# A change to a kernel

A Trainium2 kernel in raw Bass for eight cores. Each change is traced through the code before it is run; then its result is given, and at the end why.

## The inputs

From the reference program:

~~~python
kernel_name = 'mk_recurrent_d1_jaxref_2048_70be0d'
~~~

The reference program's inputs, by name, type and shape, before any split over the cores:

~~~text
L0_attn_x: float32 [4, 4096, 2048]
L0_attn_wq_down: float32 [1536, 2048]
L0_attn_wq_up: float32 [2048, 1536]
L0_attn_wq_rope: float32 [1024, 1536]
L0_attn_q_norm_w: float32 [1536]
L0_attn_wkv_down: float32 [512, 2048]
L0_attn_kv_norm_w: float32 [512]
L0_attn_wkv_up: float32 [4096, 512]
L0_attn_wk_rope: float32 [64, 2048]
L0_attn_wo: float32 [2048, 2048]
L0_ffn_gate_w: float32 [5632, 2048]
L0_ffn_up_w: float32 [5632, 2048]
L0_ffn_down_w: float32 [2048, 5632]
L0_ffn_gate_s: float32 [5632]
L0_ffn_up_s: float32 [5632]
L0_ffn_down_s: float32 [2048]
~~~

## The kernel

This version passes the check below. Parts that the changes do not touch are left out, as marked.

~~~python
import collections
import math
import numpy as np
import ml_dtypes
from contextlib import ExitStack
import concourse.bass as bass
import concourse.mybir as mybir
from concourse.bass_utils import run_bass_kernel_spmd
F32 = mybir.dt.float32
BF16 = mybir.dt.bfloat16
AF = mybir.ActivationFunctionType
ALU = mybir.AluOpType
AX = mybir.AxisListType
BF = ml_dtypes.bfloat16
B_, S, D = 4, 4096, 2048
NH, DN, DR, DV = 16, 128, 64, 128
QR, KVR, INTER = 1536, 512, 5632
NDC = D // 128
NRQ = QR // 128
NRKV = KVR // 128
# ... lines 21 to 23 left out
EPS_LN, EPS_RMS = 1e-5, 1e-6
NEG = -1.0e30
THETA = 10000.0
OWN = S // 2
# ... lines 28 to 40 left out
def _prep(inputs):
# ... lines 42 to 45 left out
    ev, od = list(range(0, DR, 2)), list(range(1, DR, 2))
    w["wkr"] = _tiles(a(inputs["L0_attn_wk_rope"])[ev + od + od + ev].T, 128, 128)
    wqr = a(inputs["L0_attn_wq_rope"])
    perm = [h * DR + d for hg in range(4) for z in (ev, od) for h in range(4 * hg, 4 * hg + 4) for d in z]
    w["wqr"] = _tiles(wqr[perm].T, 128, 256)
# ... lines 51 to 87 left out
class Gate:
    def __init__(self, e):
        self.e = e
        self.passed = {}
    def wait_ge(self, sem, n):
        if n > self.passed.get(sem.name, 0):
            self.e.wait_ge(sem, n)
            self.passed[sem.name] = n
class Tally:
    def __init__(self, sem, step=1):
        self.sem, self.step, self.n = sem, step, 0
    def up(self, ins):
        ins.then_inc(self.sem, self.step)
        self.n += self.step
        return self.n
def rank(keys):
    return {k: i + 1 for i, k in enumerate(keys)}
def r3(ap2d, nchunks):
    return ap2d.rearrange("p (a f) -> p a f", a=nchunks)
LAG = 6
NP, NPT = 4, 8
BORDER = [15, 0, 14, 1, 13, 2, 12, 3, 11, 4, 10, 5, 9, 6, 8, 7]
CSEQ = [0, 4, 1, 5, 2, 6, 3, 7]
ENGINES = 5
IORD = [i + z * NHC for i in range(NHC) for z in range(2)]
A11, A12, A22, S1, S2, S3, S4 = range(7)
def build():
# ... lines 115 to 117 left out
    xk_d = dt("xk", [S, D], F32, ein)
    csk_d = dt("csk", [128, S], F32, ein)
    csq_d = dt("csq", [256, OWN], F32, ein)
    mask_d = dt("mask", [128, 256], BF16, ein)
    wqd_d = dt("wqd", [128, NDC * QR], F32, ein)
    wkvd_d = dt("wkvd", [128, NDC * KVR], F32, ein)
    wkr_d = dt("wkr", [128, NDC * 128], F32, ein)
    wqr_d = dt("wqr", [4 * 128, NRQ * 256], F32, ein)
    wup_d = dt("wup", [NH * 128, 20 * 128], F32, ein)
# ... lines 127 to 130 left out
    qnw_d = dt("qnw", [128, NRQ], F32, ein)
    kvnw_d = dt("kvnw", [128, NRKV], F32, ein)
# ... lines 133 to 135 left out
    i16_d = dt("ident16", [128, 128], BF16, ein)
    i32_d = dt("ident32", [128, 128], F32, ein)
    out_d = dt("out", [OWN, D], F32, "ExternalOutput")
    xnscr = dt("xnscr", [4 * 128, NDC * 512], BF16, "Internal")
    kvscr = dt("kvscr", [8 * 128, NRKV * 512], BF16, "Internal")
    qpscr = dt("qpscr", [8 * 128, OWN], BF16, "Internal")
    oscr = dt("oscr", [8 * 128, NH * 256], BF16, "Internal")
    qscr = dt("qscr", [NH * 128, OWN], BF16, "Internal")
# ... lines 144 to 146 left out
    with ExitStack() as gctx:
        sbt = lambda n, sh, d: gctx.enter_context(nc.sbuf_tensor(n, sh, d))
        sem = lambda n: gctx.enter_context(nc.semaphore(n))
        sems = lambda n, k: [sem(f"{n}{i}") for i in range(k)]
        i16 = sbt("i16", [128, 128], BF16)
        i32 = sbt("i32", [128, 128], F32)
        ones = sbt("ones", [128, 128], F32)
        mask = sbt("mask_s", [128, 256], BF16)
        scq = sbt("scq", [128, NB], F32)
        stage_done = sem("stage_done")
        blk = gctx.enter_context(nc.Block())
# ... lines 158 to 174 stand in the diff
            ln = [sb(f"ln{i}", [128, 6], F32) for i in range(2)]
            sq = [sb(f"sq{i}", [128, 512], F32) for i in range(2)]
            acck = sb("acck", [128, 512], F32)
            accq = sb("accq", [128, 512], F32)
            cs = [sb(f"cs{i}", [128, 512], F32) for i in range(2)]
            dg = sb("dg", [128, 512], F32)
            rb = sb("rb", [128, 512], F32)
            rt = [sb(f"rt{i}", [64, 512], F32) for i in range(2)]
            kvst = sb("kvst", [128, NRKV * 512], BF16)
# ... lines 184 to 284 stand in the diff
                        g.wait_ge(sq_done, SQ[(n,) + job])
                        g.wait_ge(add_done, ADD[(n,) + job] - 1)
                        e.tensor_tensor(acc[:], acc[:], sq[job[1] % 2][:], ALU.add).then_inc(add_done, 1)
                    elif ev_[0] == "ka":
                        n = ev_[1]
# ... lines 290 to 300 stand in the diff
                g.wait_ge(xn_out[0], 16 * 2)
                g.wait_ge(xn_out[1], 16 * 2)
                g.wait_ge(add_done, len(ADD))
                e.nop().then_inc(stage_done, 1)
            @blk.tensor
# ... lines 306 to 316 stand in the diff
                            g.wait_ge(kvw_in[job[1]], 16)
# ... lines 318 to 349 stand in the diff
                e.nop().then_inc(stage_done, 1)
            @blk.vector
            def a_vec(e):
                g = Gate(e)
                chain = Tally(a_chain)
                def newton(cols, out_ap, mul):
                    u, w, r0, t2 = (c_[:] for c_ in cols)
                    e.wait_ge(a_chain, chain.up(e.tensor_tensor(t2, r0, r0, ALU.mult)))
                    e.wait_ge(a_chain, chain.up(e.tensor_tensor(t2, t2, u, ALU.mult)))
# ... lines 359 to 373 stand in the diff
                                                                    ALU.add, ALU.bypass)))
# ... lines 375 to 381 stand in the diff
                                                                           ALU.mult, ALU.mult)))
                        e.wait_ge(a_chain, chain.up(e.tensor_scalar(c_(3), c_(3), -0.5, 1.5, ALU.mult, ALU.add)))
                        e.wait_ge(a_chain, chain.up(e.tensor_tensor(c_(4), c_(2), c_(3), ALU.mult)))
# ... lines 385 to 396 stand in the diff
                        elif job[0] == "kr":
                            w_ = cs[n % 2]
                            g.wait_ge(job_done, JOB[(n,) + job])
                            g.wait_ge(cs_in[n % 2], 16 * (n // 2 + 1))
# ... lines 401 to 478 stand in the diff
                        if r == 0:
                            dst = acck if nm == "kv" else accq
                            past = ("kc", n - 1) if nm == "kv" else ("qc", n - 2)
                            g.wait_ge(sum_done, SUM.get(past, 0))
                        else:
                            dst = sq[r % 2]
                            g.wait_ge(add_done, SQP[(n,) + job])
                        g.wait_ge(job_done, JOB[(n,) + job])
                        e.activation(dst[:], bank(n, job)[:], AF.Square).then_inc(sq_done, 1)
                    elif ev_[0] in ("kc", "qc"):
# ... lines 489 to 505 stand in the diff
        hd0 = kctx.enter_context(nc.sbuf_tensor("hd0", [128, HW], BF16))
        cctx = gctx.enter_context(ExitStack())
        sbc = lambda n, sh, d: cctx.enter_context(nc.sbuf_tensor(n, sh, d))
        kk, vv, qn, qp = [None] * 2, [None] * 2, [None] * 2, [None] * 2
        gw, uw = [None] * 2, [None] * 2
        def head_tiles(i):
# ... lines 512 to 514 left out
            qn[i] = hd[:, S + 32 * VS:S + 32 * VS + OWN]
            qp[i] = hd[:, S + 32 * VS + OWN:HW]
            gw[i] = sbc(f"gw{i}", [128, D], BF16)
            uw[i] = sbc(f"uw{i}", [128, D], BF16)
        head_tiles(0)
        pads_set, hd_in, gu_in = sem("pads_set"), sems("hd_in", 2), sems("gu_in", 2)
        with ExitStack() as ctx:
            sb = lambda n, sh, d: ctx.enter_context(nc.sbuf_tensor(n, sh, d))
# ... lines 523 to 530 stand in the diff
            qst = [sb(f"qst{z}", [128, 512], BF16) for z in range(2)]
            stg = [sb(f"stg{k}", [128, 1024], BF16) for k in range(6)]
# ... lines 533 to 540 stand in the diff
                      ("v", 0), ("v", 2), ("v", 4), ("v", 6)]
            NPC = len(PIECES)
            def copied(g, m):
                if m >= 0:
                    g.wait_ge(act_copy if m % 2 == 0 else dve_copy, m // 2 + 1)
            def landing(m):
# ... lines 547 to 550 left out
                return r3(stv[k - 6][:], 8)[:, :, 0:128], r3(src[:], 8)
            def load_head(e, h, k):
# ... lines 553 to 556 left out
                elif k < 6:
                    z = k - 4
                    row = ((h // 4) * 2 + z) * 128 + 32 * (h % 4)
                    d, r = qp[i][z * 32:(z + 1) * 32, :], qpscr[row:row + 32, :]
                elif k < 14:
# ... lines 562 to 573 left out
                    e.dma_start(out=uw[i % 2][:, c], in_=up_d[r0:r0 + 128, c]).then_inc(gu_in[i % 2], 16)
            @blk.sync
            def r_sync(e):
                g = Gate(e)
# ... lines 578 to 584 stand in the diff
                        rows = slice(h * 128, (h + 1) * 128)
                        if kind == "q":
                            dst, src = qscr[rows, c * 512:(c + 2) * 512], stg[k]
                        elif kind == "k":
# ... lines 589 to 591 left out
                        e.dma_start(out=dst, in_=src[:]).then_inc(st_out[k], 16)
                        if k == 5:
                            for z in range(2):
                                row = ((h // 4) * 2 + z) * 128
                                g.wait_ge(rot_out, 2 * h + z + 1)
                                e.dma_start(out=qpscr[row:row + 128, (h % 4) * 512:(h % 4 + 1) * 512],
                                            in_=qst[z][:]).then_inc(qp_out[z], 16)
                for k in range(NPC):
# ... lines 600 to 615 stand in the diff
                g.wait_ge(pads_set, 1)
                for h in range(NH):
                    for z in range(2):
                        g.wait_ge(qp_out[z], 16 * h)
# ... lines 620 to 622 left out
                    e.tensor_tensor(qst[1][:], rp[2][:], rp[3][:], ALU.add).then_inc(rot_out, 1)
                    g.wait_ge(rot_out, 2 * h + 2)
                    if 1 <= h < NH - 1:
                        g.wait_ge(piece_mm, h * NPC)
                        e.dma_start(out=wup[(h + 1) % 2][:], in_=wup_d[(h + 1) * 128:(h + 2) * 128, :]).then_inc(
                            wup_in[(h + 1) % 2], 16)
                    if h == NH - 3:
                        for k in range(NPC):
                            g.wait_ge(st_out[k], 16)
# ... lines 632 to 635 left out
                g.wait_ge(wup_in[0], 16 * 8)
                g.wait_ge(wup_in[1], 16 * 8)
                e.nop().then_inc(stage_done, 1)
# ... lines 639 to 645 stand in the diff
                    g.wait_ge(rot_set, 4 * h)
                    for z in range(2):
                        for r in range(NRQ):
                            mm = e.matmul(ps_r[z][:], wqr[hg][:, r * 256 + z * 128:r * 256 + (z + 1) * 128],
                                          qraw[:, r * OWN + c0 * 512:r * OWN + (c0 + 1) * 512],
                                          start=(r == 0), stop=(r == NRQ - 1))
                        mm.then_inc(rot_mm, 1)
                    W = wup[h % 2]
                    g.wait_ge(wup_in[h % 2], 16 * (h // 2 + 1))
                    for k, (kind, cc) in enumerate(PIECES):
                        m = h * NPC + k
                        copied(g, m - 3)
                        for z in range(2):
# ... lines 659 to 665 stand in the diff
                                                  qraw[:, r * OWN + c * 512:r * OWN + (c + 1) * 512],
                                                  start=(r == 0), stop=(r == NRQ - 1))
                            elif kind == "k":
                                for r in range(NRKV):
                                    mm = e.matmul(bk, W[:, r * 128:(r + 1) * 128],
                                                  kvcn[:, r * S + c * 512:r * S + (c + 1) * 512],
                                                  start=(r == 0), stop=(r == NRKV - 1))
                            else:
                                for u in range(4):
                                    for r in range(NRKV):
                                        k0 = r * S + (c * 4 + u) * 128
                                        mm = e.matmul(bk[:, u * 128:(u + 1) * 128], kvcn[:, k0:k0 + 128],
                                                      W[:, (4 + r) * 128:(5 + r) * 128],
                                                      start=(r == 0), stop=(r == NRKV - 1))
                        mm.then_inc(piece_mm, 1)
                g.wait_ge(rot_mm, 2 * NH)
                g.wait_ge(piece_mm, NPC * NH)
                e.nop().then_inc(stage_done, 1)
            @blk.vector
            def r_vec(e):
                g = Gate(e)
                e.wait_ge(stage_done, ENGINES)
# ... lines 688 to 690 left out
                g.wait_ge(csq_in, 32)
                for h in range(NH):
# ... lines 693 to 697 left out
                    e.tensor_tensor(rp[0][:], E[:], cc, ALU.mult).then_inc(rot_set, 1)
                    e.tensor_tensor(rp[3][:], E[:], ss, ALU.mult).then_inc(rot_set, 1)
                    g.wait_ge(rot_mm, 2 * h + 2)
                    e.tensor_tensor(rp[1][:], O[:], ss, ALU.mult).then_inc(rot_set, 1)
                    e.tensor_tensor(rp[2][:], O[:], cc, ALU.mult).then_inc(rot_set, 1)
# ... lines 703 to 733 left out
        b11 = [dctx.enter_context(nc.sbuf_tensor(f"b11_{k}", [128, (PIECE[k][1] - PIECE[k][0]) * 512], BF16, side="right"))
               for k in range(3)]
# ... lines 736 to 740 left out
        with ExitStack() as ctx:
            head_tiles(1)
            sb = lambda n, sh, d: ctx.enter_context(nc.sbuf_tensor(n, sh, d))
            ps = lambda n, sh, d: ctx.enter_context(nc.psum_tensor(n, sh, d))
# ... lines 745 to 772 left out
            UNITS = []
# ... lines 774 to 784 left out
            def product_time(n):
                _, i, s_, ns, _ = UNITS[n]
                w = width(i, s_, ns)
                return 4 * w + 2 * (w // 128) * 129 + (256 if s_ == ns - 1 else 0)
            def steps():
                total = sum(product_time(n) for n in range(NU))
                lead = 4 * product_time(0)
                ev, done, halves = [], 0, 0
                parts, later = collections.deque(("gu", 1, k) for k in range(GU_PARTS)), collections.defaultdict(list)
                end = NU + LAG
                for n in range(end + 8):
# ... lines 796 to 798 left out
                    if LAG <= n < end:
                        m = n - LAG
                        ev += [("PV", m), ("merge", m)]
                        row = UNITS[m][4]
# ... lines 803 to 847 left out
            def b_sync(e):
                g = Gate(e)
                e.wait_ge(stage_done, 2 * ENGINES)
                for ev_ in EVC:
                    if ev_[0] == "S":
                        n = ev_[1]
                        h, i, s_, ns, _ = UNITS[n]
# ... lines 855 to 868 left out
            def b_gp(e):
# ... lines 870 to 904 left out
                for ev_ in EVC:
                    if ev_[0] == "norm":
                        row = ev_[1]
# ... lines 908 to 946 left out
            def b_tensor(e):
                g = Gate(e)
                e.wait_ge(stage_done, 2 * ENGINES)
                for ev_ in EVC:
                    if ev_[0] == "S":
                        n = ev_[1]
                        h, i, s_, ns, _ = UNITS[n]
# ... lines 954 to 959 left out
                        P = r3(ps_s[n % 2][:], 2)
# ... lines 961 to 966 left out
                        for z in range(2):
                            mm = e.matmul(P[:, z, 0:w], qp[h % 2][:, qs], kro[:, ks[z]],
# ... lines 969 to 1098 left out
        with ExitStack() as ctx:
            sb = lambda n, sh, d: ctx.enter_context(nc.sbuf_tensor(n, sh, d))
# ... lines 1101 to 1104 left out
            NA = 5
# ... lines 1106 to 1121 left out
            RIGHT = {"P1": b11, "P2": b21, "P3": b22, "P4": b21, "P5": b11, "P6": b11, "P7": b12}
# ... lines 1123 to 1134 left out
            CHUNKS = list(CHUNK)
# ... lines 1136 to 1411 left out
~~~

## The check

Each version is built for the chip and then run in the instruction-level simulator with its race detector on. The run must end, and the outputs must be finite and agree with the reference within bounds. A version can fail by a data race, a semaphore race, a deadlock, NaN or inf, wrong values, a read of memory that it has not written, or a refusal by the build. The simulator fills memory that was never written with NaN and refuses most reads of bytes that still belong to an earlier tile. The race detector takes semaphore waits and drains, with what follows from them, as order. Queue order serves between TensorE's matmuls and transposes, except in the row-tile case below; on another engine it does not order a compute instruction's write after an earlier compute instruction's read, whatever the distance. It also counts as data races, when nothing orders them, two engines on one PSUM bank and 32-partition quadrant, reads included; two matmuls from different row tiles of one tiling mode into one bank and quadrant; and two Pool instructions in which different Q7 cores both read or both write the same 16 partitions, the cores being counted from each operand's start partition. A wait on an engine's compute instruction covers its earlier compute instructions. Most reads of SBUF or PSUM bytes last written under another tensor's name are refused, padding included.

## Change 1, to the kernel above

~~~diff
--- before.py
+++ after.py
@@ -158,17 +158,27 @@
         kctx = gctx.enter_context(ExitStack())
         kro = kctx.enter_context(nc.sbuf_tensor("kro", [128, S], BF16))
         rctx = gctx.enter_context(ExitStack())
-        qraw = rctx.enter_context(nc.sbuf_tensor("qraw", [128, NRQ * OWN], BF16, side="right"))
+        right = lambda c, n, sh, d: c.enter_context(nc.sbuf_tensor(n, sh, d, side="right"))
+        qraw = right(rctx, "qraw", [128, NRQ * OWN], BF16)
+        with ExitStack() as xctx:
+            xb = [right(xctx, f"xb{i}", [128, D], F32) for i in range(2)]
+        wqr0 = right(rctx, "wqr0", [128, NRQ * 256], BF16)
+        wup0 = right(rctx, "wup0", [128, 20 * 128], BF16)
+        pad = right(rctx, "pad", [128, 2 * D * 2 - NRQ * 256 - 20 * 128], BF16)
+        wqr_in, wup_in = sems("r_wqr_in", 4), sems("r_wup_in", 2)
         with ExitStack() as ctx:
             sb = lambda n, sh, d: ctx.enter_context(nc.sbuf_tensor(n, sh, d))
             ps = lambda n, sh, d: ctx.enter_context(nc.psum_tensor(n, sh, d))
-            wqd = sb("wqd_s", [128, NDC * QR], BF16)
+            with ExitStack() as ectx:
+                xb += [ectx.enter_context(nc.sbuf_tensor(f"xb{i}", [128, D], F32)) for i in (2, 3)]
+                xn_early = [ectx.enter_context(nc.sbuf_tensor(f"xn{i}", [128, D], BF16)) for i in (2, 3)]
+            wqd = [None, None] + [sb(f"wqd{z}", [128, 3 * D], BF16) for z in (2, 3)]
+            wqd[0:2] = [sb(f"wqd{z}", [128, 3 * D], BF16) for z in (0, 1)]
             wkvd = sb("wkvd_s", [128, NDC * KVR], BF16)
             wkr = sb("wkr_s", [128, NDC * 128], BF16)
             qnw = sb("qnw_s", [128, NRQ], F32)
             kvnw = sb("kvnw_s", [128, NRKV], F32)
-            xb = [sb(f"xb{i}", [128, D], F32) for i in range(2)]
-            xn = [sb(f"xn{i}", [128, D], BF16) for i in range(2)]
+            xn = [sb(f"xn{i}", [128, D], BF16) for i in range(2)] + xn_early
             xt = [sb(f"xt{i}", [128, NDC * 512], BF16) for i in range(2)]
             st6 = [sb(f"st6_{i}", [128, 24], F32) for i in range(2)]
             mv = [sb(f"mv{i}", [128, 2], F32) for i in range(2)]
@@ -184,101 +194,129 @@
             sk = [sb(f"sk{i}", [128, 4], F32) for i in range(4)]
             sqc = [sb(f"sqc{i}", [128, 4], F32) for i in range(4)]
             ps_kv = [ps(f"ps_kv{i}", [128, 512], F32) for i in range(4)]
-            ps_mm = [ps(f"ps_mm{i}", [128, 512], F32) for i in range(3)]
-            ps_st = ps("ps_st", [128, 512], F32)
-            ident_in, nw_in, kvw_in, krw_in, qw_in = sem("a_ident_in"), sem("a_nw_in"), sems("a_kvw_in", 4), sem("a_krw_in"), sems("a_qw_in", 4)
-            x_in, xt_in, cs_in = sems("a_x_in", 2), sems("a_xt_in", 8), sems("a_cs_in", 2)
+            with ExitStack() as tctx:
+                ps_t = [tctx.enter_context(nc.psum_tensor(f"ps_t{i}", [128, 1024], BF16)) for i in range(4)]
+            ps_mm = [ps(f"ps_mm{i}", [128, 512], F32) for i in range(4)]
+            i16_in, consts_in = sem("a_i16_in"), sem("a_consts_in")
+            kvw_in, krw_in, qw_in = sems("a_kvw_in", 4), sem("a_krw_in"), sems("a_qw_in", 4)
+            x_in, cs_in = sems("a_x_in", 4), sems("a_cs_in", 2)
             xn_out, kv_out = sems("a_xn_out", 2), sem("a_kv_out")
             job_done, sum_done, bc_done = sem("a_job_done"), sem("a_sum_done"), sem("a_bc_done")
             ln_root, xn_done, sq_done = sem("a_ln_root"), sem("a_xn_done"), sem("a_sq_done")
-            n_root, rb_done = sem("a_n_root"), sem("a_rb_done")
+            turn_mm, xt_set = sem("a_turn_mm"), sem("a_xt_set")
+            n_root, rb_set = sem("a_n_root"), sem("a_rb_set")
             add_done = sem("a_add_done")
             ones_set, var_inv, ln_set, freed = sem("a_ones_set"), sem("a_var_inv"), sem("a_ln_set"), sem("a_freed")
-            kro_set, n_inv, u_read = sem("a_kro_set"), sem("a_n_inv"), sem("a_u_read")
+            kro_set, n_inv = sem("a_kro_set"), sem("a_n_inv")
             dg_set, kv_set = sem("a_dg_set"), sem("a_kv_set")
             a_chain = sem("a_chain")
+            TURN_JOBS = [1, 3, 5, 7, 14, 16, 18, 20]
             def sched():
-                ev = []
-                for t in range(4):
-                    ev += [("L1", 0, t), ("L2", 0, t)]
+                jobs = []
                 for n in range(0, 8, 2):
                     kv = [("kv", rc) for rc in range(NRKV)] + [("kr", 0)]
-                    jobs = ([(n, j) for j in kv + [("q", r) for r in range(4)]] + [(n + 1, j) for j in kv]
-                            + [(n, ("q", r)) for r in range(4, 12)])
-                    after = {i: [] for i in range(len(jobs))}
-                    if n > 0:
-                        after[2] += [("qc", n - 2)]
-                        after[4] += [("qd", n - 2)]
-                    after[5].append(("kc", n))
-                    after[6].append(("xs", n))
-                    after[7].append(("kd", n))
-                    after[8].append(("ka", n))
-                    after[14].append(("kc", n + 1))
-                    after[16].append(("kd", n + 1))
-                    after[17].append(("ka", n + 1))
-                    for t in range(4):
-                        after[t + 1] += [("L1", n + 1, t), ("L2", n + 1, t)]
-                        if n + 2 < 8:
-                            after[t + 13] += [("L1", n + 2, t), ("L2", n + 2, t)]
-                    for j, (m, job) in enumerate(jobs):
-                        ev.append(("job", m, job))
-                        ev += after[j]
-                ev += [("qc", 6), ("qd", 6)]
+                    jobs += ([(n, j) for j in kv + [("q", r) for r in range(4)]] + [(n + 1, j) for j in kv]
+                             + [(n, ("q", r)) for r in range(4, 12)])
+                per = len(jobs) // 4
+                turn_of, after = {}, {j: [] for j in range(-1, len(jobs) + 3)}
+                for n in range(0, 8, 2):
+                    j = n // 2 * per
+                    after[j + 4].append(("kc", n))
+                    after[j + 5].append(("kd", n))
+                    after[j + 6].append(("ka", n))
+                    after[j + 13].append(("kc", n + 1))
+                    after[j + 14].append(("kd", n + 1))
+                    after[j + 15].append(("ka", n + 1))
+                    after[j + per + 1].append(("qc", n))
+                    after[j + per + 2].append(("qd", n))
+                    after[j].append(("xs", n))
+                    for i, k in enumerate(TURN_JOBS):
+                        m, t = n + 1 + i // 4, i % 4
+                        if m < 8:
+                            turn_of[j + k] = (m, t)
+                            after[max(-1, j + k - 4)].append(("L1", m, t))
+                            after[max(-1, j + k - 3)].append(("L2", m, t))
+                ev = [("L1", 0, 0), ("L2", 0, 0), ("L1", 0, 1), ("L2", 0, 1), ("L1", 0, 2), ("L2", 0, 2), ("tn", 0, 0),
+                      ("L1", 0, 3), ("L2", 0, 3), ("tn", 0, 1), ("tn", 0, 2), ("tn", 0, 3)]
+                ev += after[-1]
+                for j, (n, job) in enumerate(jobs):
+                    if j in turn_of:
+                        ev.append(("tn",) + turn_of[j])
+                    ev.append(("job", n, job, turn_of.get(j)))
+                    ev += after[j]
+                    if j == 2:
+                        ev.append(("zero",))
+                for j in range(3):
+                    ev += after[len(jobs) + j]
                 return ev
             EV = sched()
             kinds = lambda *k: [e for e in EV if e[0] in k]
-            JOB = rank([(n,) + j for _, n, j in kinds("job")])
+            JOB = rank([(e[1],) + e[2] for e in kinds("job")])
             LASTJOB = {n: max(v for k, v in JOB.items() if k[0] == n) for n in range(8)}
+            SQ = rank([k for k in JOB if k[1] != "kr"])
+            ADD = rank([k for k in JOB if k[1] != "kr" and k[2] > 0])
+            RING = []
+            for e in EV:
+                if e[0] == "job":
+                    if e[2][0] != "kv":
+                        RING.append(("job", e[1]) + e[2])
+                    RING += [("tn",) + e[3] + (z,) for z in range(2)] if e[3] else []
+                elif e[0] == "tn" and e[1] == 0:
+                    RING += [e + (z,) for z in range(2)]
+                elif e[0] in ("kc", "qc", "ka"):
+                    RING.append(e)
+            SLOT = {k: i for i, k in enumerate(RING)}
+            TURN = rank([k for k in RING if k[0] == "tn"])
+            FREED = rank([("job", e[1]) + e[2] if e[0] == "job" else e for e in kinds("job", "kc", "qc", "ka")
+                          if not (e[0] == "job" and e[2][0] == "kv")])
+            SUM = rank(kinds("kc", "qc"))
+            TILES = [(n, t) for _, n, t in kinds("L2")]
+            XN = rank(TILES)
+            BUF = {k: i if i < 4 else i % 2 for i, k in enumerate(TILES)}
+            LOADED = {k: sum(BUF[o] == BUF[k] for o in TILES[:i + 1]) for i, k in enumerate(TILES)}
+            PAST = {k: max([i + 1 for i, o in enumerate(TILES[:XN[k] - 1]) if BUF[o] == BUF[k]], default=0) for k in TILES}
+            NEXT = {TILES[PAST[k] - 1]: k for k in TILES if PAST[k] > 0}
             XSLOT = {0: 0, 1: 1, 2: 1, 3: 0, 4: 0, 5: 1, 6: 1, 7: 0}
-            XUSE = {n: sum(XSLOT[m] == XSLOT[n] for m in range(n)) for n in range(8)}
             XPAST = {n: max([m for m in range(n) if XSLOT[m] == XSLOT[n]], default=None) for n in range(8)}
-            SQ = rank([(n,) + j for _, n, j in kinds("job") if j[0] != "kr"])
-            ADD = rank([(n,) + j for _, n, j in kinds("job") if j[0] != "kr" and j[1] > 0])
-            RING = [(n,) + j for _, n, j in kinds("job") if j[0] != "kv"]
-            SLOT = {k: i for i, k in enumerate(RING)}
-            SUM = rank(kinds("kc", "qc"))
-            XN = rank([(n, t) for _, n, t in kinds("L2")])
             SQP = {}
             for i, k in enumerate(ADD):
                 SQP[k] = max([0] + [ADD[o] for o in list(ADD)[:i] if o[2] % 2 == k[2] % 2])
+            def ring(key):
+                return (ps_t if key[0] == "tn" else ps_mm)[SLOT[key] % 4]
             def bank(n, job):
-                return ps_kv[job[1]] if job[0] == "kv" else ps_mm[SLOT[(n,) + job] % 3]
+                return ps_kv[job[1]] if job[0] == "kv" else ring(("job", n) + job)
+            def ring_free(g, key):
+                if SLOT[key] >= 4:
+                    past = RING[SLOT[key] - 4]
+                    if past[0] == "tn":
+                        g.wait_ge(xt_set, TURN[past])
+                    else:
+                        g.wait_ge(freed, FREED[past])
             @blk.sync
             def a_sync(e):
-                g = Gate(e)
-                for n, t in XN:
-                    g.wait_ge(xn_done, XN[n, t])
-                    if XPAST[n] is not None:
-                        g.wait_ge(job_done, LASTJOB[XPAST[n]])
-                        if CSEQ[XPAST[n]] < 4:
-                            m = XPAST[n] // 2
-                            g.wait_ge(xn_out[m % 2], 16 * (m // 2 + 1))
-                    e.dma_start_transpose(out=r3(xt[XSLOT[n]][:], NDC)[:, :, t * 128:(t + 1) * 128],
-                                          in_=xn[(n * 4 + t) % 2][:]).then_inc(xt_in[XSLOT[n] * 4 + t], 16)
-                    if (n, t) == (0, 1):
-                        for out_, in_ in ((qnw, qnw_d), (kvnw, kvnw_d)):
-                            e.dma_start(out=out_[:], in_=in_).then_inc(nw_in, 16)
-                        for out_, in_ in ((i32, i32_d), (i16, i16_d), (mask, mask_d)):
-                            e.dma_start(out=out_[:], in_=in_).then_inc(ident_in, 16)
-                for i in range(8):
-                    e.wait_ge(xt_in[i], 16 * 4)
+                e.dma_start(out=i16[:], in_=i16_d).then_inc(i16_in, 16)
+                for out_, in_ in ((qnw, qnw_d), (kvnw, kvnw_d), (i32, i32_d), (mask, mask_d)):
+                    e.dma_start(out=out_[:], in_=in_).then_inc(consts_in, 16)
+                e.wait_ge(i16_in, 16)
+                e.wait_ge(consts_in, 64)
                 e.nop().then_inc(stage_done, 1)
             @blk.gpsimd
             def a_gp(e):
                 g = Gate(e)
                 H = NDC * 128
-                g.wait_ge(x_in[0], 16)
+                g.wait_ge(x_in[2], 16)
                 for z in range(4):
                     e.dma_start(out=wkvd[:, z * H:(z + 1) * H], in_=wkvd_d[:, z * H:(z + 1) * H]).then_inc(kvw_in[z], 16)
+                g.wait_ge(x_in[3], 16)
                 e.dma_start(out=wkr[:], in_=wkr_d).then_inc(krw_in, 16)
-                H = NDC * QR // 4
+                H = 3 * D
                 for z in range(4):
-                    if z < 2:
-                        g.wait_ge(xn_done, 2 + z)
-                    e.dma_start(out=wqd[:, z * H:(z + 1) * H], in_=wqd_d[:, z * H:(z + 1) * H]).then_inc(qw_in[z], 16)
+                    if z >= 2:
+                        g.wait_ge(turn_mm, 8)
+                    e.dma_start(out=wqd[z][:], in_=wqd_d[:, z * H:(z + 1) * H]).then_inc(qw_in[z], 16)
                 for ev_ in EV:
                     if ev_[0] == "job":
-                        _, n, job = ev_
+                        _, n, job, _ = ev_
                         if job[0] == "kr" or job[1] == 0:
                             continue
                         acc = acck if job[0] == "kv" else accq
@@ -290,11 +328,14 @@
                         c = CSEQ[n]
                         g.wait_ge(kv_set, 4 * n + 4)
                         e.dma_start(out=kvscr[c * 128:(c + 1) * 128, :], in_=kvst[:]).then_inc(kv_out, 16)
+                        if n == 6:
+                            g.wait_ge(xn_done, 32)
+                            e.dma_start(out=wqr0[:], in_=wqr_d[0:128, :]).then_inc(wqr_in[0], 16)
+                            e.dma_start(out=wup0[:], in_=wup_d[0:128, :]).then_inc(wup_in[0], 16)
                     elif ev_[0] == "xs":
                         n = ev_[1]
                         c = CSEQ[n]
-                        for t in range(4):
-                            g.wait_ge(xt_in[XSLOT[n] * 4 + t], 16 * (XUSE[n] + 1))
+                        g.wait_ge(xt_set, TURN["tn", n, 3, 1])
                         e.dma_start(out=xnscr[c * 128:(c + 1) * 128, :], in_=xt[XSLOT[n]][:]).then_inc(
                             xn_out[(n // 2) % 2], 16)
                 g.wait_ge(kv_out, 16 * 8)
@@ -306,11 +347,18 @@
             def a_tensor(e):
                 g = Gate(e)
                 g.wait_ge(ones_set, 1)
+                g.wait_ge(i16_in, 16)
+                def turn(n, t, z):
+                    g.wait_ge(xn_done, XN[n, t])
+                    ring_free(g, ("tn", n, t, z))
+                    for d in range(8):
+                        mm = e.transpose(ring(("tn", n, t, z))[:, d * 128:(d + 1) * 128],
+                                         xn[BUF[n, t]][:, (8 * z + d) * 128:(8 * z + d + 1) * 128], i16[:])
+                    mm.then_inc(turn_mm, 1)
                 for ev_ in EV:
                     if ev_[0] == "job":
-                        _, n, job = ev_
-                        for t in range(4):
-                            g.wait_ge(xt_in[XSLOT[n] * 4 + t], 16 * (XUSE[n] + 1))
+                        _, n, job, inner = ev_
+                        g.wait_ge(xt_set, TURN["tn", n, 3, 1])
                         if job[0] == "q":
                             g.wait_ge(qw_in[job[1] // 3], 16)
                         elif job[0] == "kv":
@@ -318,32 +366,40 @@
                         else:
                             g.wait_ge(krw_in, 16)
                         if job[0] == "kv":
-                            g.wait_ge(kv_set, 4 * n)
+                            if n > 0:
+                                g.wait_ge(kv_set, 4 * (n - 1) + job[1] + 1)
                         else:
-                            g.wait_ge(freed, SLOT[(n,) + job] - 2)
+                            ring_free(g, ("job", n) + job)
                         for dc in range(NDC):
                             if job[0] == "kv":
                                 wt = wkvd[:, (job[1] * NDC + dc) * 128:(job[1] * NDC + dc + 1) * 128]
                             elif job[0] == "kr":
                                 wt = wkr[:, dc * 128:(dc + 1) * 128]
                             else:
-                                wt = wqd[:, (job[1] * NDC + dc) * 128:(job[1] * NDC + dc + 1) * 128]
+                                f = (job[1] % 3 * NDC + dc) * 128
+                                wt = wqd[job[1] // 3][:, f:f + 128]
                             mm = e.matmul(bank(n, job)[:], wt, xt[XSLOT[n]][:, dc * 512:(dc + 1) * 512],
                                           start=(dc == 0), stop=(dc == NDC - 1))
-                        mm.then_inc(job_done, 1)
+                            if dc == NDC - 1:
+                                mm.then_inc(job_done, 1)
+                            if inner and dc % 8 == 7:
+                                turn(inner[0], inner[1], dc // 8)
+                    elif ev_ == ("tn", 0, ev_[-1]):
+                        for z in range(2):
+                            turn(0, ev_[2], z)
                     elif ev_[0] in ("kc", "qc"):
                         n = ev_[1]
                         acc = acck if ev_[0] == "kc" else accq
                         g.wait_ge(add_done, ADD[(n, "kv", 3) if ev_[0] == "kc" else (n, "q", 11)])
-                        g.wait_ge(rb_done, n + 2 if ev_[0] == "qc" else n)
-                        g.wait_ge(u_read, SUM[ev_] - 1)
+                        ring_free(g, ev_)
                         for tt in range(4):
-                            mm = e.matmul(ps_st[:, tt:tt + 1], acc[:, tt * 128:(tt + 1) * 128], ones[:, 0:1],
+                            mm = e.matmul(ring(ev_)[:, tt:tt + 1], acc[:, tt * 128:(tt + 1) * 128], ones[:, 0:1],
                                           start=True, stop=True)
                         mm.then_inc(sum_done, 1)
-                    elif ev_[0] == "kd":
+                    elif ev_[0] == "ka":
                         g.wait_ge(dg_set, 4 * ev_[1] + 4)
-                        e.matmul(ps_st[:], ones[:], dg[:], start=True, stop=True).then_inc(bc_done, 1)
+                        ring_free(g, ev_)
+                        e.matmul(ring(ev_)[:], ones[:], dg[:], start=True, stop=True).then_inc(bc_done, 1)
                 g.wait_ge(job_done, len(JOB))
                 g.wait_ge(sum_done, len(SUM))
                 g.wait_ge(bc_done, 8)
@@ -359,15 +415,16 @@
                     e.wait_ge(a_chain, chain.up(e.tensor_scalar(t2, t2, -0.5 * mul, 1.5 * mul, ALU.mult, ALU.add)))
                     e.wait_ge(a_chain, chain.up(e.tensor_tensor(out_ap, r0, t2, ALU.mult)))
                 e.memset(ones[:], 1.0).then_inc(ones_set, 1)
-                e.wait_ge(a_chain, chain.up(e.memset(kro[64:128, :], 0.0)))
                 for ev_ in EV:
-                    if ev_[0] == "L1":
+                    if ev_[0] == "zero":
+                        e.wait_ge(a_chain, chain.up(e.memset(kro[64:128, :], 0.0)))
+                    elif ev_[0] == "L1":
                         _, n, t = ev_
-                        tt = n * 4 + t
-                        sl = tt % 2
-                        g.wait_ge(x_in[sl], 16 * (tt // 2 + 1))
+                        sl = t % 2
+                        g.wait_ge(x_in[BUF[n, t]], 16 * LOADED[n, t])
+                        g.wait_ge(xn_done, max(0, XN[n, t] - 2))
                         for k in range(4):
-                            st = chain.up(e.bn_stats(st6[sl][:, k * 6:(k + 1) * 6], xb[sl][:, k * 512:(k + 1) * 512]))
+                            st = chain.up(e.bn_stats(st6[sl][:, k * 6:(k + 1) * 6], xb[BUF[n, t]][:, k * 512:(k + 1) * 512]))
                         e.wait_ge(a_chain, st)
                         e.wait_ge(a_chain, chain.up(e.bn_aggr(mv[sl][:], st6[sl][:])))
                         e.wait_ge(a_chain, chain.up(e.tensor_scalar(ln[sl][:, 0:1], mv[sl][:, 1:2], EPS_LN, None,
@@ -375,7 +432,7 @@
                         e.reciprocal(ln[sl][:, 1:2], ln[sl][:, 0:1]).then_inc(var_inv, 1)
                     elif ev_[0] == "L2":
                         _, n, t = ev_
-                        sl = (n * 4 + t) % 2
+                        sl = t % 2
                         c_ = lambda i: ln[sl][:, i:i + 1]
                         g.wait_ge(ln_root, XN[n, t])
                         e.wait_ge(a_chain, chain.up(e.scalar_tensor_tensor(c_(3), c_(2), c_(2), c_(0),
@@ -385,12 +442,12 @@
                         e.scalar_tensor_tensor(c_(5), mv[sl][:, 0:1], -1.0, c_(4), ALU.mult,
                                                ALU.mult).then_inc(ln_set, 1)
                     elif ev_[0] == "job":
-                        _, n, job = ev_
+                        _, n, job, _ = ev_
                         c = CSEQ[n]
                         bk = bank(n, job)
                         if job[0] == "q":
                             r = job[1]
-                            g.wait_ge(nw_in, 32)
+                            g.wait_ge(consts_in, 64)
                             g.wait_ge(sq_done, SQ[(n,) + job])
                             e.tensor_scalar(qraw[:, r * OWN + c * 512:r * OWN + (c + 1) * 512], bk[:],
                                             qnw[:, r:r + 1], None, ALU.mult, ALU.bypass).then_inc(freed, 1)
@@ -401,78 +458,87 @@
                             g.wait_ge(kro_set, n)
                             e.tensor_tensor(rt[0][:], bk[0:64, :], w_[0:64, :], ALU.mult)
                             e.tensor_tensor(rt[1][:], bk[64:128, :], w_[64:128, :], ALU.mult).then_inc(freed, 1)
-                            e.wait_ge(freed, SLOT[(n,) + job] + 1)
+                            e.wait_ge(freed, FREED[("job", n) + job])
                             e.tensor_tensor(kro[0:64, c * 512:(c + 1) * 512], rt[0][:], rt[1][:],
                                             ALU.add).then_inc(kro_set, 1)
                     elif ev_[0] in ("kc", "qc"):
                         cols, dim = (sk, KVR) if ev_[0] == "kc" else (sqc, QR)
                         g.wait_ge(sum_done, SUM[ev_])
-                        e.tensor_scalar(cols[0][:], ps_st[:, 0:4], 1.0 / dim, EPS_RMS, ALU.mult,
-                                        ALU.add).then_inc(u_read, 1)
-                        e.wait_ge(u_read, SUM[ev_])
+                        e.tensor_scalar(cols[0][:], ring(ev_)[:, 0:4], 1.0 / dim, EPS_RMS, ALU.mult,
+                                        ALU.add).then_inc(freed, 1)
+                        e.wait_ge(freed, FREED[ev_])
                         e.reciprocal(cols[1][:], cols[0][:]).then_inc(n_inv, 1)
                     elif ev_[0] == "qd":
                         c = CSEQ[ev_[1]]
                         g.wait_ge(n_root, SUM["qc", ev_[1]])
                         newton(sqc, scq[:, c * 4:(c + 1) * 4], SCALE)
                     elif ev_[0] == "kd":
-                        g.wait_ge(n_root, SUM["kc", ev_[1]])
+                        n = ev_[1]
+                        g.wait_ge(consts_in, 64)
+                        g.wait_ge(n_root, SUM["kc", n])
                         newton(sk, sk[1][:], 1.0)
-                        g.wait_ge(ident_in, 48)
+                        g.wait_ge(bc_done, n)
                         for tt in range(4):
                             e.tensor_scalar(dg[:, tt * 128:(tt + 1) * 128], i32[:], sk[1][:, tt:tt + 1],
                                             None, ALU.mult, ALU.bypass).then_inc(dg_set, 1)
                     elif ev_[0] == "ka":
                         n = ev_[1]
-                        g.wait_ge(nw_in, 32)
-                        g.wait_ge(rb_done, n + 1)
+                        g.wait_ge(bc_done, n + 1)
+                        g.wait_ge(kv_set, 4 * n)
+                        e.tensor_copy(rb[:], ring(ev_)[:]).then_inc(freed, 1)
                         g.wait_ge(sq_done, SQ[n, "kv", 3])
                         g.wait_ge(kv_out, 16 * n)
+                        e.wait_ge(freed, FREED[ev_])
                         for rc in range(NRKV):
                             g.wait_ge(job_done, JOB[n, "kv", rc])
                             e.scalar_tensor_tensor(kvst[:, rc * 512:(rc + 1) * 512], ps_kv[rc][:],
                                                    kvnw[:, rc:rc + 1], rb[:], ALU.mult, ALU.mult).then_inc(kv_set, 1)
                 g.wait_ge(kro_set, 8)
                 g.wait_ge(kv_set, 32)
-                g.wait_ge(freed, len(RING))
+                g.wait_ge(freed, len(FREED))
                 e.nop().then_inc(stage_done, 1)
             @blk.scalar
             def a_scalar(e):
                 g = Gate(e)
-                def load(tt):
-                    row = CSEQ[tt // 4] * 512 + (tt % 4) * 128
-                    e.dma_start(out=xb[tt % 2][:], in_=xk_d[row:row + 128, :]).then_inc(x_in[tt % 2], 16)
+                def load(k):
+                    row = CSEQ[k[0]] * 512 + k[1] * 128
+                    e.dma_start(out=xb[BUF[k]][:], in_=xk_d[row:row + 128, :]).then_inc(x_in[BUF[k]], 16)
                 def load_cs(n):
                     c = CSEQ[n]
                     e.dma_start(out=cs[n % 2][:], in_=csk_d[:, c * 512:(c + 1) * 512]).then_inc(cs_in[n % 2], 16)
-                load(0)
-                load(1)
+                for t in range(4):
+                    load((0, t))
                 load_cs(0)
                 for ev_ in EV:
                     if ev_[0] == "L1":
                         _, n, t = ev_
-                        sl = (n * 4 + t) % 2
+                        sl = t % 2
                         g.wait_ge(var_inv, XN[n, t])
                         e.activation(ln[sl][:, 2:3], ln[sl][:, 1:2], AF.Sqrt).then_inc(ln_root, 1)
                     elif ev_[0] == "L2":
                         _, n, t = ev_
-                        tt = n * 4 + t
-                        sl = tt % 2
-                        if tt >= 2:
-                            pn, pt_ = (tt - 2) // 4, (tt - 2) % 4
-                            g.wait_ge(xt_in[XSLOT[pn] * 4 + pt_], 16 * (XUSE[pn] + 1))
+                        sl, i = t % 2, BUF[n, t]
+                        g.wait_ge(turn_mm, 2 * PAST[n, t])
                         g.wait_ge(ln_set, XN[n, t])
-                        e.activation(xn[sl][:], xb[sl][:], AF.Identity, bias=ln[sl][:, 5:6],
+                        e.activation(xn[i][:], xb[i][:], AF.Identity, bias=ln[sl][:, 5:6],
                                      scale=ln[sl][:, 4:5]).then_inc(xn_done, 1)
-                        if tt + 2 < 32:
+                        if (n, t) in NEXT:
                             g.wait_ge(xn_done, XN[n, t])
-                            load(tt + 2)
-                        if t == 3:
+                            load(NEXT[n, t])
+                        if t == 3 and n > 0:
                             g.wait_ge(kro_set, n - 1)
-                            if n > 0:
-                                load_cs(n)
+                            load_cs(n)
+                    elif ev_[0] == "tn":
+                        _, n, t = ev_
+                        m = XPAST[n]
+                        if m is not None and CSEQ[m] < 4:
+                            g.wait_ge(xn_out[(m // 2) % 2], 16 * (m // 4 + 1))
+                        for z in range(2):
+                            g.wait_ge(turn_mm, TURN[ev_ + (z,)])
+                            e.activation(r3(xt[XSLOT[n]][:], NDC)[:, 8 * z:8 * z + 8, t * 128:(t + 1) * 128],
+                                         r3(ring(ev_ + (z,))[:], 8), AF.Copy).then_inc(xt_set, 1)
                     elif ev_[0] == "job":
-                        _, n, job = ev_
+                        _, n, job, _ = ev_
                         if job[0] == "kr":
                             continue
                         nm, r = job
@@ -489,17 +555,13 @@
                         cols = sk if ev_[0] == "kc" else sqc
                         g.wait_ge(n_inv, SUM[ev_])
                         e.activation(cols[2][:], cols[1][:], AF.Sqrt).then_inc(n_root, 1)
-                    elif ev_[0] == "kd":
-                        n = ev_[1]
-                        g.wait_ge(bc_done, n + 1)
-                        g.wait_ge(kv_set, 4 * n)
-                        e.activation(rb[:], ps_st[:], AF.Identity).then_inc(rb_done, 1)
-                g.wait_ge(x_in[0], 16 * 16)
-                g.wait_ge(x_in[1], 16 * 16)
+                for i in range(4):
+                    g.wait_ge(x_in[i], 16 * sum(BUF[k] == i for k in TILES))
                 g.wait_ge(cs_in[0], 16 * 4)
                 g.wait_ge(cs_in[1], 16 * 4)
                 g.wait_ge(xn_done, 32)
-                g.wait_ge(rb_done, 8)
+                g.wait_ge(xt_set, 64)
+                g.wait_ge(sq_done, len(SQ))
                 g.wait_ge(n_root, len(SUM))
                 e.nop().then_inc(stage_done, 1)
         HW = S + 32 * VS + 2 * OWN
@@ -523,8 +585,8 @@
             ps = lambda n, sh, d: ctx.enter_context(nc.psum_tensor(n, sh, d))
             HEAD_PARTS, GU_PARTS = 22, 8
             kvcn = sb("kvcn", [128, NRKV * S], BF16)
-            wup = [sb(f"wup{i}", [128, 20 * 128], BF16) for i in range(2)]
-            wqr = [sb(f"wqr{i}", [128, NRQ * 256], BF16) for i in range(4)]
+            wup = [wup0, sb("wup1", [128, 20 * 128], BF16)]
+            wqr = [wqr0] + [sb(f"wqr{i}", [128, NRQ * 256], BF16) for i in range(1, 4)]
             cq = sb("cq", [128, OWN], F32)
             sn = sb("sn", [128, OWN], F32)
             rp = [sb(f"rp{j}", [128, 512], F32) for j in range(4)]
@@ -533,8 +595,8 @@
             stv = [sb(f"stv{k}", [128, 8 * VS], BF16) for k in range(4)]
             ps_r = [ps(f"ps_r{i}", [128, 512], F32) for i in range(2)]
             ps_p = [ps(f"ps_p{i}", [128, 1024], F32) for i in range(3)]
-            csq_in, wqr_in, qp_out = sem("r_csq_in"), sems("r_wqr_in", 4), sems("r_qp_out", 2)
-            kv_in, wup_in, st_out = sems("r_kv_in", 2), sems("r_wup_in", 2), sems("r_st_out", 10)
+            csq_in, qp_out = sem("r_csq_in"), sems("r_qp_out", 2)
+            kv_in, st_out = sems("r_kv_in", 8), sems("r_st_out", 10)
             rot_mm, rot_set, rot_out = sem("r_rot_mm"), sem("r_rot_set"), sem("r_rot_out")
             piece_mm, act_copy, dve_copy, ones_v = sem("r_piece_mm"), sem("r_act_copy"), sem("r_dve_copy"), sem("r_ones_v")
             PIECES = [("q", 0), ("q", 2), ("k", 0), ("k", 2), ("k", 4), ("k", 6),
@@ -578,7 +640,7 @@
                 e.wait_ge(stage_done, ENGINES)
                 for c in range(8):
                     e.dma_start(out=r3(kvcn[:], NRKV)[:, :, c * 512:(c + 1) * 512],
-                                in_=r3(kvscr[c * 128:(c + 1) * 128, :], NRKV)).then_inc(kv_in[c // 4], 16)
+                                in_=r3(kvscr[c * 128:(c + 1) * 128, :], NRKV)).then_inc(kv_in[c], 16)
                 for h in range(NH):
                     for k, (kind, c) in enumerate(PIECES):
                         copied(g, h * NPC + k)
@@ -600,16 +662,14 @@
                     g.wait_ge(st_out[k], 16 * NH)
                 for z in range(2):
                     g.wait_ge(qp_out[z], 16 * NH)
-                for z in range(2):
-                    g.wait_ge(kv_in[z], 64)
+                for c in range(8):
+                    g.wait_ge(kv_in[c], 16)
                 e.nop().then_inc(stage_done, 1)
             @blk.gpsimd
             def r_gp(e):
                 g = Gate(e)
                 e.wait_ge(stage_done, ENGINES)
-                e.dma_start(out=wqr[0][:], in_=wqr_d[0:128, :]).then_inc(wqr_in[0], 16)
-                for i in range(2):
-                    e.dma_start(out=wup[i][:], in_=wup_d[i * 128:(i + 1) * 128, :]).then_inc(wup_in[i], 16)
+                e.dma_start(out=wup[1][:], in_=wup_d[128:256, :]).then_inc(wup_in[1], 16)
                 for hg in range(1, 4):
                     e.dma_start(out=wqr[hg][:], in_=wqr_d[hg * 128:(hg + 1) * 128, :]).then_inc(wqr_in[hg], 16)
                 e.memset(qp[0][64:128, :], 0.0).then_inc(pads_set, 1)
@@ -639,7 +699,10 @@
             @blk.tensor
             def r_tensor(e):
                 g = Gate(e)
-                e.wait_ge(stage_done, ENGINES)
+                g.wait_ge(freed, len(FREED))
+                g.wait_ge(sq_done, len(SQ))
+                g.wait_ge(kv_set, 32)
+                g.wait_ge(xt_set, 64)
                 for h in range(NH):
                     hg, c0 = h // 4, h % 4
                     g.wait_ge(wqr_in[hg], 16)
@@ -659,7 +722,7 @@
                             c = cc + z
                             bk = ps_p[m % 3][:, z * 512:(z + 1) * 512]
                             if kind != "q":
-                                g.wait_ge(kv_in[c // 4], 64)
+                                g.wait_ge(kv_in[c], 16)
                             if kind == "q":
                                 for r in range(NRQ):
                                     mm = e.matmul(bk, W[:, (8 + r) * 128:(9 + r) * 128],
~~~

### Trace

1. The diff in order.
 - Allocation: `xb0/xb1` go on the right side and are released; `wqr0`, `wup0`, `pad` take their place. `xb2/3`, `xn2/3` are released under `wqd2/wqd3`. PSUM `ps_t0..3` lies under `ps_mm0..3`, and `ps_st` goes.
 - Semaphores: `xt_in`, `nw_in`, `ident_in`, `u_read`, `rb_done` go; `turn_mm`, `xt_set`, `i16_in`, `consts_in` come; `x_in` becomes 4.
 - `sched()` is rewritten with `TURN_JOBS`; new tables `RING`, `FREED`, `TURN`, `BUF`, `PAST`, `NEXT`.
 - Sync loses the DMA transposes; GpSimd gates `wqd` halves and prefetches `wqr0/wup0`; TensorE transposes inside jobs; VectorE copies `rb`; ScalarE copies the transposes to `xt`.
 - Second stage: `wup`, `wqr` reuse the prefetched tensors, `kv_in` becomes 8, TensorE drops its `stage_done` wait.

2. Overlay sizes. `xb0+xb1` is 2·2048·4 = 16384 B. `wqr0` 6144 + `wup0` 5120 + `pad` 2560·2 = 5120 gives 16384 B. `xb2,xb3,xn2,xn3` is 8192·2 + 4096·2 = 24576 B; `wqd2+wqd3` is 2·12288 = 24576 B, and these two are allocated first after the release. The regions coincide.

3. Space. First stage: `xb` moves and `wqd` keeps its bytes, so no growth. Second stage grows by `pad`, 5120 B. Printed terms: `kro` 8192, `qraw` 49152, right block 16384, constants about 1856, `hd0` 24640 with VS=129, `gw/uw` 8192, `kvcn` 32768, `wup1` 5120, `wqr1..3` 18432, `cq/sn` 16384, `rp` 8192, `qst` 2048, `stg` 12288, `stv` 8256. The sum is 211904 B against about 212,800 B (about 208 KiB). VS is not printed; each unit adds 128 B, so up to about 136 fits, and one-column-padded V blocks (129, as in `product_time`) do. PSUM: 4 + 4 banks.

4. Do the `wqd2/3` loads hit live tiles? `BUF` sends only tiles 0..3 to buffers 0..3; later ones use `i % 2`. GpSimd does `g.wait_ge(turn_mm, 8)`: four tiles, two turns each. Each turn waits `xn_done`, ScalarE waited `ln_set`, VectorE's `bn_stats` came before it and waited `x_in`. All readers and writers of the old names precede the load. `wqr0/wup0` wait `xn_done` 32, the last reader of `xb0/1`; VectorE's reads follow by `ln_set`.

5. `xn` and `xb` reuse. Tile 4, (1,0), has buffer 0, `PAST`=1, and waits `turn_mm` 2. Tile 6 has `PAST`=5 and waits 10. `NEXT` issues the load after the past tile's `xn_done`. `LOADED` counts are per buffer: tile 4 waits `x_in[0]` 32. VectorE's `mv`/`ln` reuse waits `xn_done` XN-2. Each closes.

6. Ring order. `RING` places a job, then its two turns; TensorE calls `ring_free` for the job, then `turn` after dc 7 and dc 15. They match. For job 1 (kv, not in the ring) only turns enter. A q job's bank is read by ScalarE's Square and by VectorE; VectorE waits `sq_done` before the `freed` instruction, so `freed` covers both readers. A turn's bank is read only by ScalarE, ending in `xt_set`. `kc`, `qc`, `ka` banks are read by VectorE with `freed`. `FREED` ranks those events in EV order, which is VectorE's increment order. Neither a reader nor a writer shares a bank with another engine unordered.

7. Names and written bits on the shared banks. A turn writes eight 128-column bf16 blocks, the full 2 KiB, before ScalarE reads. A job and `ka` write all 512 fp32 columns with `start` on the first matmul. `kc/qc` write columns 0..3 and VectorE reads just those. Nothing is read under a stale name. A turn falls in the middle of a job's accumulation, but in another bank; the Trainium skill limits the clearing to the bank written.

8. Can ScalarE at `tn` and TensorE wait for each other? The event stands before job j, while its second turn comes after job j's last matmul. Job j with slot s, s+1, s+2 needs slots s-4..s-2, all from earlier events, whose squares and copies ScalarE has already issued. The turn needs L2 at j+k-3, earlier. L2 itself waits the tile two back: for k=18 that is the turn at 14, before event 15. Across pairs, k=23 waits 18 and k=25 waits 20. The `xn_out` waits refer to long-issued `xs` events. No cycle.

9. `xt` reuse. n=2 writes slot 1 from job 14; its last readers, n=1 jobs, end at 13, and `turn_mm` comes from TensorE after them. n=3 writes slot 0 from job 23; n=0 ended at 21, and `xn_out[0]` 16 covers the spill. n=5: past 2, `xn_out[1]` 16. n=7: past 4, `xn_out[0]` 32, the second DMA on it. Readers wait `TURN[n,3,1]`; for n=1 that is job 7, used at 9; for n=2 job 20, used at 22.

10. KV banks and scratch. kv n waits `kv_set` 4(n-1)+rc+1; `ka` n is at 6, next kv at 9; `ka` n+1 at 15, next at 22. `rb` is rewritten after `kv_set` 4n and read after the `freed` wait. `dg` is rewritten after `bc_done` n. `sk[1]` is rewritten after `bc_done` n+1, which follows `dg_set`, so the earlier VectorE reads are ordered. `cs` reload for (n,3) waits `kro_set` n-1; at n=2 that is kr of n=0, job 4, before event 17.

11. End of schedule. 88 jobs; `qc` 6 at after[89], `qd` at after[90]; keys reach 90 and three tails are appended. GpSimd's `xn_done` 32 at `ka` 6 (72) follows L2 (7,3) at 70. `kvnw` in `ka` is covered by the `consts_in` wait in `kd`.

12. Early second stage on TensorE. Its first acts read `wqr0` and `qraw` and write `ps_r`. `freed` full covers `qraw` and ring readers; `kv_set` 32 the `ps_kv` VectorE readers; `sq_done` full and `xt_set` 64 the ScalarE readers. `wqr_in[0]` and `wup_in[0]` cover the prefetch. Could its second `stage_done` increment satisfy another's wait for 5? It follows `rot_mm`, `piece_mm` and copies that need the other engines past that wait, so no. `kv_in[c]` 16 is one DMA each. `wup_in[0]` totals 8 loads, as awaited.

13. Legality and values. Transposes write the input dtype, bf16; ScalarE may read bf16 from PSUM; casts stay on GpSimd. `wqd` index `(r%3·16+dc)·128` ends at 6144, inside the tile. The `xt` layout equals the former transpose.

14. Forecast: a pass. The riskiest access is the `ps_t`/`ps_mm` ring shared by three engines, closed by `ring_free` with `freed` and `xt_set`. What remains open is the unprinted VS in the space sum.

Verdict before the run: it passes the check (chance of passing: 83 in 100).

### Result

The version passed the check. It also gave the right result on a Trainium2 chip.

## Why change 1 passed

A near version failed with a data race:

~~~text
PsumBankConflict: PSUM bank conflict (core 0): Activation READ(ps_t) and the earlier PE WRITE(ps_t) both use PSUM bank 7, partitions 0-31, and nothing orders them: the earlier instruction is PE instruction #8 and engine Activation is only synchronized with PE instructions through #4.
Prior Instruction I-315 :  PE Matmult out=[dt.bfloat16@ps_t_set+896:[[1024, 128], [1, 128]]] in=[dt.bfloat16@i16_set:[[128, 128], [1, 128]], dt.bfloat16@xn0_set+896:[[2048, 128], [1, 128]]] start_tensor_calc=True stop_tensor_calc=True is_transpose=True tile_size=(128, 128) tile_position=(0, 0)  update:S[a_turn_mm]++1
[cut]
~~~

From that version to this one (the hunks that bear on the fault; 12 others are left out):

~~~diff
--- before.py
+++ after.py
@@ -195,6 +195,7 @@
             sqc = [sb(f"sqc{i}", [128, 4], F32) for i in range(4)]
             ps_kv = [ps(f"ps_kv{i}", [128, 512], F32) for i in range(4)]
-            ps_mm = [ps(f"ps_mm{i}", [128, 512], F32) for i in range(3)]
-            ps_t = ps("ps_t", [128, 1024], BF16)
+            with ExitStack() as tctx:
+                ps_t = [tctx.enter_context(nc.psum_tensor(f"ps_t{i}", [128, 1024], BF16)) for i in range(4)]
+            ps_mm = [ps(f"ps_mm{i}", [128, 512], F32) for i in range(4)]
             i16_in, consts_in = sem("a_i16_in"), sem("a_consts_in")
             kvw_in, krw_in, qw_in = sems("a_kvw_in", 4), sem("a_krw_in"), sems("a_qw_in", 4)
@@ -255,7 +256,18 @@
             SQ = rank([k for k in JOB if k[1] != "kr"])
             ADD = rank([k for k in JOB if k[1] != "kr" and k[2] > 0])
-            RING = ([("job", e[1]) + e[2] if e[0] == "job" else e for e in kinds("job", "kc", "qc", "ka")
-                     if not (e[0] == "job" and e[2][0] == "kv")])
+            RING = []
+            for e in EV:
+                if e[0] == "job":
+                    if e[2][0] != "kv":
+                        RING.append(("job", e[1]) + e[2])
+                    RING += [("tn",) + e[3] + (z,) for z in range(2)] if e[3] else []
+                elif e[0] == "tn" and e[1] == 0:
+                    RING += [e + (z,) for z in range(2)]
+                elif e[0] in ("kc", "qc", "ka"):
+                    RING.append(e)
             SLOT = {k: i for i, k in enumerate(RING)}
+            TURN = rank([k for k in RING if k[0] == "tn"])
+            FREED = rank([("job", e[1]) + e[2] if e[0] == "job" else e for e in kinds("job", "kc", "qc", "ka")
+                          if not (e[0] == "job" and e[2][0] == "kv")])
             SUM = rank(kinds("kc", "qc"))
             TILES = [(n, t) for _, n, t in kinds("L2")]
@@ -271,9 +283,14 @@
                 SQP[k] = max([0] + [ADD[o] for o in list(ADD)[:i] if o[2] % 2 == k[2] % 2])
             def ring(key):
-                return ps_mm[SLOT[key] % 3]
+                return (ps_t if key[0] == "tn" else ps_mm)[SLOT[key] % 4]
             def bank(n, job):
                 return ps_kv[job[1]] if job[0] == "kv" else ring(("job", n) + job)
-            def turned(g, n, t, z):
-                g.wait_ge(xt_set, 4 * (XN[n, t] - 1) + z + 1)
+            def ring_free(g, key):
+                if SLOT[key] >= 4:
+                    past = RING[SLOT[key] - 4]
+                    if past[0] == "tn":
+                        g.wait_ge(xt_set, TURN[past])
+                    else:
+                        g.wait_ge(freed, FREED[past])
             @blk.sync
             def a_sync(e):
@@ -333,15 +350,14 @@
                 g.wait_ge(i16_in, 16)
                 def turn(n, t, z):
-                    k = 4 * (XN[n, t] - 1) + z
                     g.wait_ge(xn_done, XN[n, t])
-                    g.wait_ge(xt_set, k - 1)
-                    for d in range(4):
-                        s = (k % 2) * 512 + d * 128
-                        mm = e.transpose(ps_t[:, s:s + 128], xn[BUF[n, t]][:, (4 * z + d) * 128:(4 * z + d + 1) * 128], i16[:])
+                    ring_free(g, ("tn", n, t, z))
+                    for d in range(8):
+                        mm = e.transpose(ring(("tn", n, t, z))[:, d * 128:(d + 1) * 128],
+                                         xn[BUF[n, t]][:, (8 * z + d) * 128:(8 * z + d + 1) * 128], i16[:])
                     mm.then_inc(turn_mm, 1)
                 for ev_ in EV:
                     if ev_[0] == "job":
                         _, n, job, inner = ev_
-                        turned(g, n, 3, 3)
+                        g.wait_ge(xt_set, TURN["tn", n, 3, 1])
                         if job[0] == "q":
                             g.wait_ge(qw_in[job[1] // 3], 16)
@@ -367,8 +383,8 @@
                             if dc == NDC - 1:
                                 mm.then_inc(job_done, 1)
-                            if inner and dc % 4 == 3:
-                                turn(inner[0], inner[1], dc // 4)
+                            if inner and dc % 8 == 7:
+                                turn(inner[0], inner[1], dc // 8)
                     elif ev_ == ("tn", 0, ev_[-1]):
-                        for z in range(4):
+                        for z in range(2):
                             turn(0, ev_[2], z)
                     elif ev_[0] in ("kc", "qc"):
@@ -518,9 +534,8 @@
                         if m is not None and CSEQ[m] < 4:
                             g.wait_ge(xn_out[(m // 2) % 2], 16 * (m // 4 + 1))
-                        for z in range(4):
-                            k = 4 * (XN[n, t] - 1) + z
-                            g.wait_ge(turn_mm, k + 1)
-                            e.activation(r3(xt[XSLOT[n]][:], NDC)[:, 4 * z:4 * z + 4, t * 128:(t + 1) * 128],
-                                         r3(ps_t[:, (k % 2) * 512:(k % 2 + 1) * 512], 4), AF.Copy).then_inc(xt_set, 1)
+                        for z in range(2):
+                            g.wait_ge(turn_mm, TURN[ev_ + (z,)])
+                            e.activation(r3(xt[XSLOT[n]][:], NDC)[:, 8 * z:8 * z + 8, t * 128:(t + 1) * 128],
+                                         r3(ring(ev_ + (z,))[:], 8), AF.Copy).then_inc(xt_set, 1)
                     elif ev_[0] == "job":
                         _, n, job, _ = ev_
~~~

The easiest place to break is the transposes' PSUM space, which TensorE fills while ScalarE empties it. The near version kept one bank, `ps_t`, split into halves by `(k % 2) * 512`.

Its `g.wait_ge(xt_set, k - 1)` asks for 0 at k = 1. TensorE therefore fills the upper half while ScalarE, past `g.wait_ge(turn_mm, k + 1)` = 1, reads the lower. The message shows exactly this. The prior instruction is PE #8, writing `ps_t_set+896` from `xn0_set+896` (z = 1, d = 3). Activation is synchronized only through #4, the last transpose of z = 0.

The byte ranges differ but the bank is the same. The deciding rule, from the check's text and the message, is that two engines on one PSUM bank and 32-partition quadrant must be ordered, reads included. The Trainium skill's PSUM page agrees: hardware does not arbitrate, and disjoint columns still collide.

Here a turn writes eight blocks, a whole bank, and `ring` picks one of four by `SLOT[key] % 4`. A job's two turns take the next two slots, so neighbours never share a bank. `ring_free` makes TensorE wait `xt_set` or `freed` for the use four slots back. ScalarE waits `TURN[ev_ + (z,)]`, the turn that filled its bank.

The trace in hindsight. The forecast was right. Step 6 decided it: the order of `RING` matches TensorE's calls, and `freed` or `xt_set` covers every reader of a bank. Step 8 rules out the matching deadlock. One slip, without effect on the forecast: step 1 lists `RING` among the new tables, while the diff redefines a `RING` that the kernel already had. Recounted: 88 jobs in groups of 22, keys up to 90, the `xn_out` values 16, 16 and 32, and eight loads on `wup_in[0]`. The SBUF sum of 211904 B with VS = 129 also adds up, leaving about 900 B. Step 3 rested on VS, which is not printed; the build accepting the version settles that it fits. The chip run gave the right result as well.

To carry over. When transposes and their copies out share PSUM between TensorE and ScalarE, check ownership by whole bank rather than by column range, and match each slot's reuse wait to the engine that read it last.
